# A change to a kernel

A Trainium2 kernel in raw Bass. Each change is traced through the code before it is run; then its result is given, and at the end why.

## The inputs

From the reference program:

~~~python
kernel_name = 'mk_metaformer_d1_conv_nchw384_r2_16ce35'
~~~

The reference program's inputs, by name, type and shape:

~~~text
x: float32 [16, 192, 32, 32]
L0_conv_temperature: float32 [8, 1, 1]
L0_conv_qkv_w: float32 [576, 192]
L0_conv_qkv_b: float32 [576]
L0_conv_proj_w: float32 [192, 192]
L0_conv_proj_b: float32 [192]
L0_ffn_gate_w: float32 [192, 4]
L0_ffn_gate_b: float32 [4]
L0_ffn_w1: float32 [4, 192, 768]
L0_ffn_b1: float32 [4, 768]
L0_ffn_w2: float32 [4, 768, 192]
L0_ffn_b2: float32 [4, 192]
~~~

## The kernel

This version passes the check below. Parts that the changes do not touch are left out, as marked.

~~~python
from contextlib import ExitStack
import concourse.bass as bass
from concourse import mybir
F32 = mybir.dt.float32
F16 = mybir.dt.float16
I32 = mybir.dt.int32
ALU = mybir.AluOpType
ACT = mybir.ActivationFunctionType
AX = mybir.AxisListType
B, C, NTOK = 16, 192, 1024
NH, HD = 8, 24
P = 128
HC = C // 2
NT = NTOK // P
# ... lines 15 to 23 stand in the diff
UNITS = NH * NT
PRING = 8
QRING = 2
LN1_EPS, LN2_EPS, NORM_EPS = 1e-6, 1e-5, 1e-12
MAGIC = 1597463007.0
PRODUCTS = [(0, 0, P), (1, 1, P), (2, 2, P), (0, 3, P), (1, 4, 64)]
class Steps:
    def __init__(self, eng, sem, base=0):
        self.eng, self.sem, self.base, self.n = eng, sem, base, 0
    def mark(self, ins):
        ins.then_inc(self.sem, 1)
        self.n += 1
        return self.n
    def wait(self, n):
        self.eng.wait_ge(self.sem, self.base + n)
    def now(self, ins):
        self.wait(self.mark(ins))
# ... lines 41 to 49 left out
def mean_and_var(eng, steps, stats, mean, var, t, eps, done=None):
# ... lines 51 to 54 left out
    steps.mark(eng.tensor_scalar(t, t, 0.5, 0.0, ALU.mult, ALU.add))
    steps.now(eng.tensor_scalar(var, var, 1.0 / C, eps, ALU.mult, ALU.add))
    steps.now(eng.tensor_tensor(t, t, t, ALU.mult))
    last = eng.tensor_tensor(var, var, t, ALU.add)
    if done is None:
# ... lines 60 to 65 stand in the diff
        out += [(k, r - lag) for lag, k in enumerate("abc") if 0 <= r - lag < NT]
    return out
ROUND0, ROUND = 13, 5
POST_SLOTS = [(1, 3, 4), (1, 3, 4)] + [(3, 4)] * (NT - 1)
def unit_jobs():
    post = iter(post_order())
    jobs = {u: [("x", u)] for u in range(NT)}
    jobs.update({u: [next(post)] for u in range(NT, ROUND0 - 1)})
    jobs[ROUND0 - 1] = [("n", 0)]
    for r in range(NT + 2):
        u = ROUND0 + ROUND * r
        jobs.update({u + v: [] for v in range(ROUND)})
        if r < NT:
# ... lines 79 to 94 stand in the diff
    return not isinstance(img, int) or img + 1 < B
def has_post(img):
    return not isinstance(img, int) or img >= 1
def jobs_at(img, u):
# ... lines 99 to 111 stand in the diff
        return ctx.enter_context(nc.semaphore(name))
    x_img = x.rearrange("b (k c) h w -> b c k (h w)", k=2)
    x1_img = x1_tokens.rearrange("(b t p) c -> b p t c", p=P, t=NT)
    ident = sb("ident", [P, P])
    ident16 = sb("ident16", [P, P], F16)
    w_qkv = sb("w_qkv", [P, 5, QKV], F16)
    w_proj = sb("w_proj", [HC, 2, C])
    bias_qkv = sb("bias_qkv", [P, QKV])
# ... lines 120 to 127 stand in the diff
    var = sb("var", [P, NT])
    rstd = sb("rstd", [P, NT])
    tmp8 = sb("tmp8", [P, NT])
# ... lines 131 to 144 stand in the diff
    o_rec = sb("o_rec", [P, NH])
    o_t = sb("o_t", [HC, 2, 2, P])
    x1 = sb("x1", [P, NT, C])
    flat = probs[:, :, :].rearrange("p r n -> p (r n)")
    w_src = flat[0:HC, 0:6 * 2 * C].rearrange("p (j c) -> p j c", j=6)
    p_src = flat[0:HC, 2304:2304 + 2 * C].rearrange("p (j c) -> p j c", j=2)
    w_f32 = flat[:, 3072:3072 + 3 * QKV].rearrange("p (s n) -> p s n", s=3)
    ps_s = ctx.enter_context(nc.psum_tensor("ps_s", [P, 2, 2, HALF], F32))
    ps_o = ctx.enter_context(nc.psum_tensor("ps_o", [P, 2, HALF], F32))
    ps_m = ctx.enter_context(nc.psum_tensor("ps_m", [P, 2, HALF], F32))
    s_const = sem("s_const")
    s_zero = sem("s_zero")
    s_x1_free = sem("s_x1_free")
    s_wload = sem("s_wload")
    s_bload = sem("s_bload")
# ... lines 160 to 165 stand in the diff
            wv = qkv_w.rearrange("(j r) c -> r j c", r=HC)
# ... lines 167 to 175 stand in the diff
            pool.memset(ident16[:, :], 0.0).then_inc(s_zero, 1)
            pool.wait_ge(s_zero, 2)
            for m in (ident, ident16):
                pool.affine_select(out=m[:, :], in_=m[:, :], compare_op=ALU.not_equal, fill=1.0, base=0,
                                   pattern=[[-1, P]], channel_multiplier=1).then_inc(s_const, 1)
            own = Steps(pool, s_const, 2)
            own.now(pool.memset(v_aug[:, :, :, :, HD:HD + 1], 1.0))
            own.now(pool.memset(v_aug[:, :, :, :, HD + 1:32], 0.0))
            pool.memset(x1[:, 0, 0:1], 0.0).then_inc(s_x1_free, 16)
        @block.tensor
        def _(pe):
            pe.wait_ge(s_const, 1)
            pe.wait_ge(s_wload, 48)
            n = 0
            for s, lo in ((0, 0), (1, P), (2, 64)):
                for j in range(6):
                    if n >= 2:
                        pe.wait_ge(s_wt_free, n - 1)
                    pe.transpose(ps_m[:, n % 2, 0:HC], w_src[:, j, lo:lo + P], ident[0:HC, 0:HC]).then_inc(s_wt, 1)
                    n += 1
            for k in range(2):
                for j in range(2):
                    pe.wait_ge(s_wt_free, n - 1)
                    pe.transpose(ps_m[0:HC, n % 2, 0:HC], p_src[:, j, k * HC:(k + 1) * HC],
                                 ident[0:HC, 0:HC]).then_inc(s_wt, 1)
                    n += 1
        @block.vector
        def _(dve):
            st = Steps(dve, s_setup)
            n = 0
            for s in range(3):
                for j in range(6):
                    dve.wait_ge(s_wt, n + 1)
                    dve.tensor_scalar(w_f32[:, s, j * HC:(j + 1) * HC], ps_m[:, n % 2, 0:HC], WSCALE, None,
                                      ALU.mult).then_inc(s_wt_free, 1)
                    n += 1
            for k in range(2):
                for j in range(2):
                    dve.wait_ge(s_wt, n + 1)
                    dve.tensor_copy(w_proj[:, k, j * HC:(j + 1) * HC],
                                    ps_m[0:HC, n % 2, 0:HC]).then_inc(s_wt_free, 1)
                    n += 1
            dve.wait_ge(s_wt_free, n)
            st.now(dve.tensor_copy(w_qkv[:, 0:3, :], w_f32))
            st.now(dve.tensor_tensor(w_qkv[:, 3, :], w_f32[:, 0, :], w_qkv[:, 0, :], ALU.subtract))
            st.now(dve.tensor_tensor(w_qkv[0:64, 4, :], w_f32[0:64, 1, :], w_qkv[0:64, 1, :], ALU.subtract))
            dve.wait_ge(s_bload, 48)
            st.now(dve.memset(minus_half[:, :], -0.5))
            st.now(dve.tensor_scalar(shift[:, 0, :], temps[:, :], -1.0, None, ALU.mult))
# ... lines 225 to 231 stand in the diff
    s_xn = sem("s_xn")
    s_qk = sem("s_qk")
    s_scores = sem("s_scores")
    s_probs = sem("s_probs")
# ... lines 236 to 240 left out
    s_res = sem("s_res")
    s_sumsq = sem("s_sumsq")
    s_inv = sem("s_inv")
    s_post = sem("s_post")
    def wait_taken(eng, img, job):
# ... lines 246 to 259 stand in the diff
    def scores(pe, img, par, u):
        g, m, j = u // (UNITS // 2), u % (UNITS // 2) // GH, u % GH
        h = g * GH + j
        if u == 0:
            last = jobs_of(img - 1)
            for kind in "qk":
                wait_taken(pe, img, last.index((kind, NT - 1)) - len(last))
# ... lines 267 to 274 stand in the diff
        g, m = p // (UNITS // 4), p % (UNITS // 4) // 2
        if f == 0:
            pe.wait_ge(s_probs, UNITS * img + 2 * p + 2)
        if p % (UNITS // 4) == 0 and not (isinstance(img, int) and img == 0 and g == 0):
            pe.wait_ge(s_o, 4 * img + 2 * g + f - 1)
        for u in (2 * p, 2 * p + 1):
            j = u % GH
            mm = pe.matmul(ps_o[32 * j:32 * j + 32, f, :], v_aug[:, par, m, g * GH + j, :],
                           probs[:, u % PRING, f * HALF:(f + 1) * HALF], start=(m == 0), stop=(m == NT - 1))
        mm.then_inc(s_pv, 1)
    def products(pe, out, slot, cols):
        for i, (c, w, rows) in enumerate(PRODUCTS):
            mm = pe.matmul(out, xn_t[0:rows, slot, c, :], w_qkv[0:rows, w, cols], start=(i == 0), stop=(i == 4))
# ... lines 288 to 295 stand in the diff
        if kind == "x":
            if t == 0:
                pe.wait_ge(s_x, 16 * (img + 2))
            for k in range(2):
                mm = pe.transpose(bank[:, k * HC:(k + 1) * HC], x_in[:, k, tile], ident[0:HC, 0:HC])
        elif kind == "n":
            pe.wait_ge(s_xn, npre + t + 1)
            b16 = bank.bitcast(F16)
            for k in range(3):
                mm = pe.transpose(b16[:, k * P:(k + 1) * P], xn_split[:, t % 2, k * P:(k + 1) * P], ident16[:, :])
        elif kind in "uv":
# ... lines 307 to 309 left out
            mm = products(pe, bank[:, 0:QCOLS], t % 2, slice(off, off + QCOLS))
        elif kind in "qk":
            if kind == "q":
                pe.wait_ge(s_qk, npre + t + 1)
            b16 = bank.bitcast(F16)
            for h in range(NH):
                mm = pe.transpose(b16[0:4 * HD, h * P:(h + 1) * P],
                                  qk_split[:, t % QRING, NH * "qk".index(kind) + h, :, :].rearrange("p a d -> p (a d)"),
                                  ident16[:, :])
        elif kind == "a":
            if t == 0:
                pe.wait_ge(s_o, 4 * img)
            for g in range(2):
                mm = pe.transpose(bank[:, g * P:(g + 1) * P], o_sb[:, 1 - par, g, tile], ident[:, :])
        elif kind == "b":
            wait_taken(pe, img, ("a", t))
            for k in range(2):
                mm = pe.transpose(bank[0:HC, k * P:(k + 1) * P], o_norm[:, t % 2, k * HC:(k + 1) * HC], ident[:, :])
        else:
            wait_taken(pe, img, ("b", t))
            for k in range(2):
                mm = pe.matmul(bank[:, 0:C], o_t[:, t % 2, k, :], w_proj[:, k, :], start=(k == 0), stop=(k == 1))
        mm.then_inc(s_job, 1)
    def pe_image(pe, img, par, attend=True):
# ... lines 334 to 344 left out
    def act_image(act, img, par, attend=True):
        n = 0
        for u in range(UNITS):
            if attend:
                act.wait_ge(s_scores, UNITS * img + u + 1)
                if not (isinstance(img, int) and UNITS * img + u < PRING):
                    act.wait_ge(s_pv, UNITS * img + 2 * ((u - PRING) // 2) + 2)
                h = u // (UNITS // 2) * GH + u % GH
# ... lines 353 to 366 stand in the diff
        dve.wait_ge(s_pv, UNITS * img + UNITS // 2 * (g + 1) - 1 + f)
# ... lines 368 to 375 stand in the diff
        nxt = 1 - par
        if kind == "x":
            if t == 0 and not (isinstance(img, int) and img == -1):
                dve.wait_ge(s_res, img + 1)
            dve.bn_stats(stats[:, t, :], bank[:, 0:C])
            dve.tensor_copy(x_tok[:, t, :], bank[:, 0:C]).then_inc(s_job_done, 1)
        elif kind == "u":
            dve.scalar_tensor_tensor(qk[:, t, :, :].rearrange("p h d -> p (h d)")[:, 0:QCOLS], bank[:, 0:QCOLS],
                                     1.0 / WSCALE, bias_qkv[:, 0:QCOLS], ALU.mult, ALU.add).then_inc(s_job_done, 1)
        elif kind == "v":
            dve.scalar_tensor_tensor(v_aug[:, nxt, t, :, 0:HD], bank[:, HC:HC + C].rearrange("p (h d) -> p h d", d=HD),
                                     1.0 / WSCALE, bias_qkv[:, 2 * C:QKV].rearrange("p (h d) -> p h d", d=HD),
# ... lines 388 to 395 stand in the diff
            post.now(dve.reciprocal(o_rec[:, :], o[:, :, HD]))
            dve.tensor_tensor(o_norm[:, t % 2, :].rearrange("p (h d) -> p h d", d=HD), o[:, :, 0:HD],
                              o_rec[:, :].unsqueeze(2).to_broadcast([P, NH, HD]), ALU.mult).then_inc(s_job_done, 1)
        elif kind == "b":
            dve.tensor_copy(o_t[:, t % 2, :, :].rearrange("p k n -> p (k n)"),
                            bank[0:HC, 0:2 * P]).then_inc(s_job_done, 1)
        else:
            if t == 0:
                dve.wait_ge(s_x1_free, 16 * img)
                if not has_pre(img):
                    dve.wait_ge(s_res, img)
            dve.tensor_tensor(x1[:, t, :], bank[:, 0:C], x_res[:, nxt, t, :], ALU.add).then_inc(s_job_done, 1)
    def split_rows(dve, img, t, pre):
        if t == 0:
            dve.wait_ge(s_rstd, img + 2)
        else:
            dve.wait_ge(s_xn, NT * (img + 1) + t)
# ... lines 413 to 417 left out
        dve.tensor_tensor(xn_split[:, t % 2, C:2 * C], xn[:, :], xn_split[:, t % 2, 0:C],
                          ALU.subtract).then_inc(s_xn, 1)
    def head_norms(dve, img, t, pre):
        wait_taken(dve, img, ("v", t))
        if not (isinstance(img, int) and img == -1 and t == 0):
            dve.wait_ge(s_sumsq, NT * (img + 1) + t)
        pre.now(dve.tensor_tensor(qk_sq[:, :, :], qk[:, t, :, :], qk[:, t, :, :], ALU.mult))
        dve.tensor_reduce(sumsq[:, t, :], qk_sq[:, :, :], AX.X, ALU.add).then_inc(s_sumsq, 1)
    def split_heads(dve, img, t, pre, part):
        q2, k2 = (qk[:, t, NH * i:NH * (i + 1), :].unsqueeze(2).to_broadcast([P, NH, 2, HD]) for i in range(2))
        qs, ks = (qk_split[:, t % QRING, NH * i:NH * (i + 1), :, :] for i in range(2))
        if part == 0:
            dve.wait_ge(s_inv, NT * (img + 1) + t + 1)
            pre.now(dve.scalar_tensor_tensor(qk[:, t, :, :],
                                             inv_norm[:, t, :].unsqueeze(2).to_broadcast([P, 2 * NH, HD]),
                                             1.0 / NORM_EPS, qk[:, t, :, :], ALU.min, ALU.mult))
        elif part == 1:
            if t >= QRING:
                wait_taken(dve, img, ("k", t - QRING))
            pre.mark(dve.tensor_copy(qs[:, :, 0:4:2, :], q2))
            pre.now(dve.tensor_copy(ks[:, :, 0:2, :], k2))
            pre.mark(dve.tensor_tensor(qs[:, :, 1:4:2, :], q2, qs[:, :, 0:4:2, :], ALU.subtract))
        else:
            dve.tensor_tensor(ks[:, :, 2:4, :], k2, ks[:, :, 0:2, :], ALU.subtract).then_inc(s_qk, 1)
    def pool_image(pool, img, par):
        pool.wait_ge(s_var, img + 2)
        pool.tensor_tensor(rstd[:, :], var[:, :], minus_half[:, 0:NT], ALU.pow).then_inc(s_rstd, 1)
        for t in range(NT):
            pool.wait_ge(s_sumsq, NT * (img + 1) + t + 1)
# ... lines 447 to 451 left out
        pool.tensor_tensor(x_res[:, 1 - par, :, :], x_tok[:, :, :],
                           bias_proj[:, :].unsqueeze(1).to_broadcast([P, NT, C]), ALU.add).then_inc(s_res, 1)
    def dve_image(dve, img, par, attend=True):
        n = 0
        pre = Steps(dve, s_pre, PRE_STEPS * (img + 1))
        post = Steps(dve, s_post, POST_STEPS * (img - 1))
        if has_pre(img) and not (isinstance(img, int) and img == -1):
            dve.wait_ge(s_xn, NT * (img + 1))
            dve.wait_ge(s_qk, NT * (img + 1))
        for u in range(UNITS):
            if u in (1, 2) and has_post(img):
                take_o(dve, img - 1, 1 - par, 1, u - 1)
# ... lines 464 to 472 stand in the diff
                    mean_and_var(dve, pre, stats, mean[:, :], var[:, :], tmp8[:, :], LN1_EPS, s_var)
                if u == ROUND0 - 2:
                    for t in range(2):
                        split_rows(dve, img, t, pre)
# ... lines 477 to 486 stand in the diff
            assert pre.n == PRE_STEPS, (pre.n, PRE_STEPS)
# ... lines 488 to 494 stand in the diff
                for k in range(2):
                    sp_image(sp, i * 2 + 1 + k)
            sp_image(sp, B - 1)
            sp_image(sp, B)
            sp.wait_ge(s_x1_free, 16 * (B + 1))
        @block.tensor
        def _(pe):
            pe_image(pe, -1, 1, attend=False)
            pe_image(pe, 0, 0)
            with pe.Fori(0, B // 2 - 1) as i:
                for k in range(2):
                    pe_image(pe, i * 2 + 1 + k, 1 - k)
            pe_image(pe, B - 1, 1)
            pe_image(pe, B, 0, attend=False)
        @block.scalar
        def _(act):
            act_image(act, -1, 1, attend=False)
            act_image(act, 0, 0)
            with act.Fori(0, B // 2 - 1) as i:
# ... lines 514 to 519 stand in the diff
            pool_image(pool, 0, 0)
            with pool.Fori(0, B // 2 - 1) as i:
                for k in range(2):
                    pool_image(pool, i * 2 + 1 + k, 1 - k)
        @block.vector
        def _(dve):
            dve_image(dve, -1, 1, attend=False)
            dve_image(dve, 0, 0)
            with dve.Fori(0, B // 2 - 1) as i:
                for k in range(2):
                    dve_image(dve, i * 2 + 1 + k, 1 - k)
            dve_image(dve, B - 1, 1)
            dve_image(dve, B, 0, attend=False)
BT = 4
BTOK = BT * P
NBLK = B * NTOK // BTOK
STEPS = NE * NK
# ... lines 537 to 543 stand in the diff
    post = not isinstance(blk, int) or blk >= 1
    pre = not isinstance(blk, int) or blk + 1 < NBLK
    jobs = []
    if post and F_AT <= n < F_AT + BT:
# ... lines 548 to 552 left out
    return jobs
def mlp_job_base(blk):
    if isinstance(blk, int) and blk <= 0:
        return (BT + 1) * (blk + 1)
# ... lines 557 to 563 stand in the diff
        return ctx.enter_context(nc.semaphore(name))
    x1_blk = x1_tokens.rearrange("(q t p) c -> q p t c", p=P, t=BT)
# ... lines 566 to 582 stand in the diff
    var = sb("m_var", [P, BT])
    rstd = sb("m_rstd", [P, BT])
    tmp4 = sb("m_tmp4", [P, BT])
# ... lines 586 to 600 left out
    gates_w = sb("gates_w", [P, 2, BT, NE])
    y_out = sb("y_out", [HC, 2, BTOK])
    ps_h = ctx.enter_context(nc.psum_tensor("ps_h", [P, HBUF, BTOK], F32))
# ... lines 604 to 644 stand in the diff
        def _(pool):
            pool.memset(ident[:, :], 0.0).then_inc(s_zero, 1)
            pool.memset(ident16[:, :], 0.0).then_inc(s_zero, 1)
            pool.memset(lower[:, :, :], 0.0).then_inc(s_zero, 1)
            pool.wait_ge(s_zero, 3)
            for m in (ident, ident16):
                pool.affine_select(out=m[:, :], in_=m[:, :], compare_op=ALU.not_equal, fill=1.0, base=0,
                                   pattern=[[-1, P]], channel_multiplier=1).then_inc(s_const, 1)
            own = Steps(pool, s_const, 2)
            for i in range(1, NE):
                own.now(pool.memset(lower[:, i, 0:i], 1.0))
            pool.memset(y_out[:, 0, 0:1], 0.0).then_inc(s_out, 16)
        @block.tensor
        def _(pe):
            pe.wait_ge(s_const, 1)
            pe.wait_ge(s_bl, 16 * 7)
            pe.transpose(ps_j[:, 0:NE * NK], stage_b[:, :], ident[0:NE * NK, 0:NE * NK]).then_inc(s_b1, 1)
# ... lines 662 to 677 stand in the diff
    s_w1 = sem("m_h")
    s_gelu = sem("m_gelu")
    s_h = sem("m_hsplit")
# ... lines 681 to 689 left out
    def sp_block(sp, blk, img, half):
        if not isinstance(blk, int) or blk >= 1:
            sp.wait_ge(s_job_done, mlp_job_base(blk) + BT)
            sp.dma_start(out_img[img][:, :, half * BTOK:(half + 1) * BTOK], y_out[:, :, :]).then_inc(s_out, 16)
        if not isinstance(blk, int) or blk + 2 < NBLK:
            nxt = blk + 2 if isinstance(blk, int) else (blk + 2) % NBLK
            sp.wait_ge(s_acc0, blk + 2)
            sp.dma_start(x1_in[:, :, :], x1_blk[nxt]).then_inc(s_x1, 16)
    def first_product(pe, blk, par, n):
# ... lines 699 to 703 left out
        for i, (c, w, rows) in enumerate(PRODUCTS):
            mm = pe.matmul(ps_h[:, n % HBUF, :], w1_sb[0:rows, e, w, k * P:(k + 1) * P], xn_t[0:rows, par, c, :],
                           start=(i == 0), stop=(i == 4))
        mm.then_inc(s_w1, 1)
    def second_product(pe, blk, n):
# ... lines 709 to 712 left out
        for t in range(BT):
            y = ps_y[:, e % 2, t // 2, (t % 2) * C:(t % 2 + 1) * C]
            tok = slice(t * P, (t + 1) * P)
            for i, (hp, wp) in enumerate(((0, 0), (0, 1), (1, 0))):
                mm = pe.matmul(y, h_split[:, n % HSPLIT, hp, tok], w2_sb[:, e, wp, k, :],
                               start=(k == 0 and i == 0 and t % 2 == 0), stop=(k == NK - 1 and i == 2),
                               skip_group_check=True)
        mm.then_inc(s_w2, 1)
    def pe_mlp_job(pe, blk, par, base, j, job):
        kind, t = job
        if not (first(blk) and j == 0):
            pe.wait_ge(s_job_done, base + j)
        if kind == "f":
            if t == 0:
                pe.wait_ge(s_acc, NE * blk)
            for k in range(2):
                mm = pe.transpose(ps_j[0:HC, k * P:(k + 1) * P], acc[:, 1 - par, t, k * HC:(k + 1) * HC], ident[:, :])
        elif kind == "n":
# ... lines 731 to 733 left out
            for k in range(3):
                mm = pe.transpose(b16[:, k * P:(k + 1) * P], xn_split[:, t, k * P:(k + 1) * P], ident16[:, :])
        else:
            for t in range(BT):
                for i, (c, w, rows) in enumerate(PRODUCTS):
                    mm = pe.matmul(ps_j[:, t * NE:(t + 1) * NE], xn_t[0:rows, 1 - par, c, t * P:(t + 1) * P],
                                   wg_sb[0:rows, w, :], start=(i == 0), stop=(i == 4))
        mm.then_inc(s_job, 1)
    def pe_block(pe, blk, par, main=True):
# ... lines 743 to 753 left out
    def act_block(act, blk, main=True):
        for n in range(STEPS):
            if main:
# ... lines 757 to 759 left out
                act.activation(h_split[:, n % HSPLIT, 0, :], ps_h[:, n % HBUF, :], ACT.Gelu, bias=bias1[:, n:n + 1],
                               scale=1.0 / WSCALE)
                if not (isinstance(blk, int) and STEPS * blk + n < HBUF):
                    act.wait_ge(s_h, STEPS * blk + n - HBUF + 1)
                act.activation(h_f32[:, n % HBUF, :], ps_h[:, n % HBUF, :], ACT.Gelu, bias=bias1[:, n:n + 1],
                               scale=1.0 / WSCALE).then_inc(s_gelu, 1)
# ... lines 766 to 775 left out
    def add_expert(dve, blk, par, e, own):
        dve.wait_ge(s_w2, STEPS * blk + (e + 1) * NK)
        for t in range(BT):
            ins = dve.scalar_tensor_tensor(acc[:, par, t, :], ps_y[:, e % 2, t // 2, (t % 2) * C:(t % 2 + 1) * C],
# ... lines 780 to 784 left out
    def mlp_dve_job(dve, blk, par, base, j, job, pre):
        kind, t = job
# ... lines 787 to 827 left out
    def start_acc(dve, blk, nxt, t, pre):
        src = x1_in[:, t, :]
        for e in range(NE):
            ins = dve.scalar_tensor_tensor(acc[:, nxt, t, :], bias2[:, e, :], gates[:, nxt, t, e:e + 1], src,
                                           ALU.mult, ALU.add)
            src = acc[:, nxt, t, :]
# ... lines 834 to 838 left out
    def dve_block(dve, blk, par, main=True):
# ... lines 840 to 842 left out
        nxt = 1 - par
        pre = Steps(dve, s_pre, MLP_PRE_STEPS * (blk + 1))
# ... lines 845 to 847 left out
        for n in range(STEPS):
# ... lines 849 to 852 left out
            if has_pre:
                if n == 3:
                    dve.wait_ge(s_x1, 16 * (blk + 2))
# ... lines 856 to 862 left out
                if n == 8:
                    if not first(blk):
                        dve.wait_ge(s_xn, blk + 1)
# ... lines 866 to 871 left out
                if n == 10:
                    dve.tensor_tensor(xn_split[:, :, C:2 * C], xn[:, :, :], xn_split[:, :, 0:C],
                                      ALU.subtract).then_inc(s_xn, 1)
# ... lines 875 to 877 left out
            if has_pre:
                if n == GATE_AT:
                    gate_weights(dve, blk, nxt, pre)
                if n in (18, 19, 21, 22):
                    start_acc(dve, blk, nxt, (18, 19, 21, 22).index(n), pre)
        if has_pre:
            assert pre.n == MLP_PRE_STEPS, pre.n
# ... lines 885 to 891 stand in the diff
                for k in range(2):
                    sp_block(sp, i * 2 + 1 + k, i, k)
            sp_block(sp, NBLK - 1, B - 1, 0)
            sp_block(sp, NBLK, B - 1, 1)
            sp.wait_ge(s_out, 16 * (NBLK + 1))
        @block.tensor
        def _(pe):
            pe_block(pe, -1, 1, main=False)
            pe_block(pe, 0, 0)
            with pe.Fori(0, NBLK // 2 - 1) as i:
                for k in range(2):
                    pe_block(pe, i * 2 + 1 + k, 1 - k)
            pe_block(pe, NBLK - 1, 1)
            pe_block(pe, NBLK, 0, main=False)
        @block.scalar
        def _(act):
            act_block(act, -1, main=False)
            act_block(act, 0)
            with act.Fori(0, NBLK // 2 - 1) as i:
                for k in range(2):
                    act_block(act, i * 2 + 1 + k)
            act_block(act, NBLK - 1)
        @block.gpsimd
        def _(pool):
            pool_block(pool, 0)
            with pool.Fori(0, NBLK // 2 - 1) as i:
                for k in range(2):
                    pool_block(pool, i * 2 + 1 + k)
            pool_block(pool, NBLK - 1)
        @block.vector
        def _(dve):
            dve_block(dve, -1, 1, main=False)
            dve_block(dve, 0, 0)
            with dve.Fori(0, NBLK // 2 - 1) as i:
                for k in range(2):
                    dve_block(dve, i * 2 + 1 + k, 1 - k)
            dve_block(dve, NBLK - 1, 1)
            dve_block(dve, NBLK, 0, main=False)
_INS = ['x', 'L0_conv_temperature', 'L0_conv_qkv_w', 'L0_conv_qkv_b', 'L0_conv_proj_w', 'L0_conv_proj_b',
        'L0_ffn_gate_w', 'L0_ffn_gate_b', 'L0_ffn_w1', 'L0_ffn_b1', 'L0_ffn_w2', 'L0_ffn_b2']
_OUTS = [((B, C, 32, 32), 'float32')]
# ... lines 933 to 942 stand in the diff
    from concourse.bass_utils import run_bass_kernel_spmd as _run
    nc = _bacc.Bacc("TRN2", target_bir_lowering=False, num_devices=1)
    arrays, args = {}, []
    for name in _INS:
        a = _np.ascontiguousarray(inputs[name])
        arrays[f"in_{name}_dram"] = a
        args.append(nc.dram_tensor(f"in_{name}_dram", a.shape, mybir.dt.from_np(a.dtype), kind="ExternalInput").ap())
    for i, (shape, dtype) in enumerate(_OUTS):
        dt = mybir.dt.from_np(_np.dtype(dtype))
        args.append(nc.dram_tensor(f"out_{i}_dram", shape, dt, kind="ExternalOutput").ap())
# ... lines 953 to 955 left out
~~~

## The check

Each version is built for the chip and then run in the instruction-level simulator with its race detector on. The run must end, and the outputs must be finite and agree with the reference within bounds. A version can fail by a data race, a semaphore race, a deadlock, NaN or inf, wrong values, a read of memory that it has not written, or a refusal by the build. The simulator fills memory that was never written with NaN and refuses most reads of bytes that still belong to an earlier tile.

## Change 1, to the kernel above

~~~diff
--- before.py
+++ after.py
@@ -15,9 +15,11 @@
 HALF = 512
 QKV = 3 * C
 QCOLS = QKV // 2
+WSCALE = 64.0
 NE, HID = 4, 4 * C
 NK = HID // P
-WSCALE = 64.0
+WPIECES = 5
+WUNIT = 12
 EXP_RANGE = 60.0
 KROWS = 4 * HD
 GH = NH // 2
@@ -60,6 +62,56 @@
         steps.now(last)
     else:
         last.then_inc(done, 1)
+class Mlp:
+    def __init__(self, nc, ctx):
+        def sb(name, shape, dt=F32):
+            return ctx.enter_context(nc.sbuf_tensor(name, shape, dt))
+        even = sb("even", [P, 2 * NH * NTOK], F16)
+        self.w1 = even[:, 0:NE * 5 * HID].rearrange("p (e s n) -> p e s n", e=NE, s=5)
+        self.stacks_even = even[0:KROWS, :].rearrange("p (a h n) -> p a h n", a=2, h=NH)
+        heads = sb("heads", [P, NE * 2 * NK * C], F16)
+        nqk = NT * 2 * C
+        self.w2 = heads[:, :].rearrange("p (e s k c) -> p e s k c", e=NE, s=2, k=NK)
+        self.qk = heads[:, 0:2 * nqk].bitcast(F32).rearrange("p (t h d) -> p t h d", t=NT, h=2 * NH)
+        self.qk_split = heads[:, 2 * nqk:2 * nqk + QRING * 8 * C].rearrange("p (r h a d) -> p r h a d", r=QRING, a=4, d=HD)
+        tokens = sb("tokens", [P, 2 * NTOK + NT * C])
+        self.stage1 = tokens[:, 0:3 * HID].rearrange("p (s n) -> p s n", s=3)
+        self.stage2 = tokens[:, 3 * HID:3 * HID + NK * C].rearrange("p (k c) -> p k c", k=NK)
+        self.x_in = tokens[0:HC, 0:2 * NTOK].rearrange("p (k n) -> p k n", k=2)
+        self.x_tok = tokens[:, 2 * NTOK:].rearrange("p (t c) -> p t c", t=NT)
+        self.stage_g = sb("stage_g", [P, 3, NE])
+        self.stage_b = sb("stage_b", [NE * NK, P])
+        self.bias2 = sb("bias2", [P, NE, C])
+        self.bias_g = sb("bias_g", [P, NE])
+        self.s_bl = ctx.enter_context(nc.semaphore("m_b_load"))
+        self.s_load = ctx.enter_context(nc.semaphore("m_w_load"))
+        self.s_split = ctx.enter_context(nc.semaphore("m_w_split"))
+    def load_small(self, dma, gate_w, gate_b, b1, b2):
+        for s, (lo, hi) in enumerate(((0, P), (P, C), (64, C))):
+            dma(self.stage_g[0:hi - lo, s, :], gate_w[lo:hi, :]).then_inc(self.s_bl, 16)
+        dma(self.stage_g[64:P, 1, :], gate_w[0:64, :]).then_inc(self.s_bl, 16)
+        dma(self.stage_b[:, :], b1.rearrange("e (k p) -> (e k) p", p=P)).then_inc(self.s_bl, 16)
+        dma(self.bias2[:, :, :], b2.rearrange("(a e) c -> a e c", a=1).to_broadcast([P, NE, C])).then_inc(self.s_bl, 16)
+        dma(self.bias_g[:, :], gate_b.rearrange("(a e) -> a e", a=1).to_broadcast([P, NE])).then_inc(self.s_bl, 16)
+    def load_expert(self, sp, e, w1, w2):
+        for s, (lo, hi, at) in enumerate(((0, P, 0), (P, C, 0), (64, C, 0))):
+            sp.dma_start(self.stage1[at:at + hi - lo, s, :], w1[e, lo:hi, :]).then_inc(self.s_load, 16)
+        sp.dma_start(self.stage1[64:P, 1, :], w1[e, 0:64, :]).then_inc(self.s_load, 16)
+        sp.dma_start(self.stage2[:, :, :], w2[e].rearrange("(k p) c -> p k c", p=P)).then_inc(self.s_load, 16)
+    def split_piece(self, dve, e, i):
+        w1, w2, a, b = self.w1, self.w2, self.stage1, self.stage2
+        if i == 0:
+            dve.wait_ge(self.s_load, 80 * (e + 1))
+        if i < 2:
+            dst, src = ((w1[:, e, 0:3, :], a[:, :, :]), (w2[:, e, 0, :, :], b[:, :, :]))[i]
+            dve.tensor_scalar(dst, src, WSCALE, None, ALU.mult).then_inc(self.s_split, 1)
+            return
+        if i == 2:
+            dve.wait_ge(self.s_split, WPIECES * e + 2)
+        src, hi, lo = ((a[:, 0, :], w1[:, e, 0, :], w1[:, e, 3, :]),
+                       (a[0:64, 1, :], w1[0:64, e, 1, :], w1[0:64, e, 4, :]),
+                       (b[:, :, :], w2[:, e, 0, :, :], w2[:, e, 1, :, :]))[i - 2]
+        dve.scalar_tensor_tensor(lo, src, WSCALE, hi, ALU.mult, ALU.subtract).then_inc(self.s_split, 1)
 def post_order():
     out = []
     for r in range(NT + 2):
@@ -79,16 +131,15 @@
             jobs[u].append(("u", r))
             jobs[u + 1].append(("v", r))
         if r >= 2:
-            jobs[u].append(("q", r - 2))
-            jobs[u + 2].append(("k", r - 2))
+            jobs[u + 1].append(("q", r - 2))
+            jobs[u + 3].append(("k", r - 2))
         if r + 1 < NT:
             jobs[u + 2].append(("n", r + 1))
         for v in POST_SLOTS[r] if r <= NT else ():
             jobs[u + v].append(next(post))
-    assert next(post, None) is None and jobs[ROUND0 + ROUND * (NT + 1) + 2][-1] == ("k", NT - 1)
+    assert next(post, None) is None and jobs[ROUND0 + ROUND * (NT + 1) + 3][-1] == ("k", NT - 1)
     return jobs
 JOBS = unit_jobs()
-ON_SCALAR = "kn"
 PRE_STEPS = 63
 POST_STEPS = 8
 def has_pre(img):
@@ -99,13 +150,19 @@
     return [(k, t) for k, t in JOBS.get(u, []) if (has_post(img) if k in "abc" else has_pre(img))]
 def jobs_of(img):
     return [j for u in range(UNITS) for j in jobs_at(img, u)]
-def count(jobs, scalar=None):
-    return sum(scalar is None or (k in ON_SCALAR) == scalar for k, _ in jobs)
+def on_scalar(img, kind):
+    if isinstance(img, int) and img == -1:
+        return kind in "qkn"
+    if isinstance(img, int) and img == B:
+        return kind == "b"
+    return kind in "qn"
+def count(img, jobs, scalar=None):
+    return sum(scalar is None or on_scalar(img, k) == scalar for k, _ in jobs)
 def jobs_before(img, scalar=None):
     if isinstance(img, int) and img <= 1 or isinstance(img, int) and img == B:
-        return sum(count(jobs_of(i), scalar) for i in range(-1, img))
-    return jobs_before(1, scalar) + count(jobs_of(2), scalar) * (img - 1)
-def attention_phase(nc, ctx, x, temp, qkv_w, qkv_b, proj_w, proj_b, x1_tokens):
+        return sum(count(i, jobs_of(i), scalar) for i in range(-1, img))
+    return jobs_before(1, scalar) + count(2, jobs_of(2), scalar) * (img - 1)
+def attention_phase(nc, ctx, mlp, mlp_args, x, temp, qkv_w, qkv_b, proj_w, proj_b, x1_tokens):
     def sb(name, shape, dt=F32):
         return ctx.enter_context(nc.sbuf_tensor(name, shape, dt))
     def sem(name):
@@ -120,8 +177,7 @@
     bias_proj = sb("bias_proj", [P, C])
     temps = sb("temps", [P, NH])
     shift = sb("shift", [P, 2, NH])
-    x_in = sb("x_in", [HC, 2, NTOK])
-    x_tok = sb("x_tok", [P, NT, C])
+    x_in, x_tok = mlp.x_in, mlp.x_tok
     x_res = sb("x_res", [P, 2, NT, C])
     stats = sb("stats", [P, NT, 6])
     mean = sb("mean", [P, NT])
@@ -131,14 +187,13 @@
     xn = sb("xn", [P, C])
     xn_split = sb("xn_split", [P, 2, 2 * C], F16)
     xn_t = sb("xn_t", [P, 2, 3, P], F16)
-    qk = sb("qk", [P, NT, 2 * NH, HD])
+    qk, qk_split = mlp.qk, mlp.qk_split
     qk_sq = sb("qk_sq", [P, 2 * NH, HD])
     sumsq = sb("sumsq", [P, NT, 2 * NH])
     inv_norm = sb("inv_norm", [P, NT, 2 * NH])
     minus_half = sb("minus_half", [P, 2 * NH])
-    qk_split = sb("qk_split", [P, QRING, 2 * NH, 4, HD], F16)
     v_aug = sb("v_aug", [P, 2, NT, NH, 32])
-    stacks = sb("stacks", [KROWS, 2, 2, NH, NTOK], F16)
+    stacks = [mlp.stacks_even, sb("stacks_odd", [KROWS, 2, NH, NTOK], F16)]
     probs = sb("probs", [P, PRING, NTOK])
     o_sb = sb("o_sb", [P, 2, 2, NTOK])
     o_norm = sb("o_norm", [P, 2, C])
@@ -160,6 +215,7 @@
     s_wt = sem("s_wt")
     s_wt_free = sem("s_wt_free")
     s_setup = sem("s_setup")
+    s_x = sem("s_x")
     with nc.Block() as block:
         @block.sync
         def _(sp):
@@ -167,9 +223,14 @@
             sp.dma_start(w_src[:, :, 0:C], wv).then_inc(s_wload, 16)
             sp.dma_start(w_src[:, :, C:2 * C], wv).then_inc(s_wload, 16)
             sp.dma_start(p_src, proj_w.rearrange("(j r) c -> r j c", r=HC)).then_inc(s_wload, 16)
+            sp.dma_start(x_in[:, :, :], x_img[0]).then_inc(s_x, 16)
             sp.dma_start(bias_qkv[:, :], qkv_b.rearrange("(a n) -> a n", a=1).to_broadcast([P, QKV])).then_inc(s_bload, 16)
             sp.dma_start(bias_proj[:, :], proj_b.rearrange("(a n) -> a n", a=1).to_broadcast([P, C])).then_inc(s_bload, 16)
             sp.dma_start(temps[:, :], temp.rearrange("h a b -> (a b) h").to_broadcast([P, NH])).then_inc(s_bload, 16)
+        @block.scalar
+        def _(act):
+            gate_w, gate_b, w1, b1, w2, b2 = mlp_args
+            mlp.load_small(act.dma_start, gate_w, gate_b, b1, b2)
         @block.gpsimd
         def _(pool):
             pool.memset(ident[:, :], 0.0).then_inc(s_zero, 1)
@@ -225,7 +286,6 @@
             st.now(dve.tensor_tensor(shift[:, 1, :], shift[:, 0, :], temps[:, :], ALU.max))
             st.now(dve.tensor_scalar(shift[:, 0, :], shift[:, 1, :], -EXP_RANGE, 0.0, ALU.add, ALU.max))
             st.now(dve.tensor_scalar(shift[:, 1, :], shift[:, 0, :], -1.0, None, ALU.mult))
-    s_x = sem("s_x")
     s_job = sem("s_job")
     s_job_done = sem("s_job_done")
     s_job_act = sem("s_job_act")
@@ -246,14 +306,26 @@
         n = job if isinstance(job, int) else jobs_of(img).index(job)
         if n < 0:
             img, n = img - 1, n + len(jobs_of(img - 1))
-        scalar = jobs_of(img)[n][0] in ON_SCALAR
+        scalar = on_scalar(img, jobs_of(img)[n][0])
         eng.wait_ge(s_job_act if scalar else s_job_done,
-                    jobs_before(img, scalar) + count(jobs_of(img)[:n + 1], scalar))
+                    jobs_before(img, scalar) + count(img, jobs_of(img)[:n + 1], scalar))
+    def job_bank(img, n):
+        if isinstance(img, int) and img == B and n % 6 >= 2:
+            return ps_s[:, (n % 6 - 2) // 2, n % 2, :]
+        return ps_m[:, n % 2, :]
     def sp_image(sp, img):
         if not isinstance(img, int) or img + 2 < B:
             sp.wait_ge(s_job, jobs_before(img) + jobs_of(img).index(("x", NT - 1)) + 1)
             nxt = img + 2 if isinstance(img, int) else (img + 2) % B
             sp.dma_start(x_in[:, :, :], x_img[nxt]).then_inc(s_x, 16)
+        if isinstance(img, int) and img == B - 1:
+            sp.wait_ge(s_job, jobs_before(B - 1))
+            sp.wait_ge(s_xn, NT * B)
+            sp.wait_ge(s_res, B)
+            for e in range(NE):
+                if e:
+                    sp.wait_ge(mlp.s_split, WPIECES * e)
+                mlp.load_expert(sp, e, mlp_args[2], mlp_args[4])
         if has_post(img):
             wait_taken(sp, img, ("c", NT - 1))
             sp.dma_start(x1_img[img - 1], x1[:, :, :]).then_inc(s_x1_free, 16)
@@ -267,8 +339,8 @@
         if not (isinstance(img, int) and UNITS * img + u < 2):
             pe.wait_ge(s_probs, UNITS * img + (u - 1))
         for f in range(2):
-            mm = pe.matmul(ps_s[:, u % 2, f, :], stacks[:, par, 1, h, m * P:(m + 1) * P],
-                           stacks[:, par, 0, h, f * HALF:(f + 1) * HALF], start=True, stop=True)
+            mm = pe.matmul(ps_s[:, u % 2, f, :], stacks[par][:, 1, h, m * P:(m + 1) * P],
+                           stacks[par][:, 0, h, f * HALF:(f + 1) * HALF], start=True, stop=True)
         mm.then_inc(s_scores, 1)
     def pv(pe, img, par, k):
         p, f = k // 2, k % 2
@@ -288,8 +360,13 @@
         return mm
     def pe_job(pe, img, par, n, job):
         kind, t = job
-        bank = ps_m[:, n % 2, :]
-        if not (isinstance(img, int) and img == -1 and n < 2):
+        bank = job_bank(img, n)
+        if isinstance(img, int) and img == B and n == 2:
+            pe.wait_ge(s_probs, UNITS * B)
+        elif isinstance(img, int) and img == B and n > 2:
+            if n >= 6:
+                wait_taken(pe, img, n - 6)
+        elif not (isinstance(img, int) and img == -1 and n < 2):
             wait_taken(pe, img, n - 2)
         tile = slice(t * P, (t + 1) * P)
         npre = NT * (img + 1)
@@ -353,14 +430,18 @@
                 act.activation(probs[:, u % PRING, :], ps_s[:, u % 2, :, :].rearrange("p f n -> p (f n)"),
                                ACT.Exp, bias=shift[:, 1, h:h + 1], scale=temps[:, h:h + 1]).then_inc(s_probs, 1)
             for kind, t in jobs_at(img, u):
-                if kind in ON_SCALAR:
+                scalar, bank = on_scalar(img, kind), job_bank(img, n)
+                if scalar:
                     act.wait_ge(s_job, jobs_before(img) + n + 1)
-                if kind == "n":
+                if scalar and kind == "n":
                     act.activation(xn_t[:, t % 2, :, :].rearrange("p k n -> p (k n)"),
-                                   ps_m[:, n % 2, :].bitcast(F16)[:, 0:3 * P], ACT.Copy).then_inc(s_job_act, 1)
-                elif kind in ON_SCALAR:
-                    act.activation(stacks[:, 1 - par, "qk".index(kind), :, t * P:(t + 1) * P],
-                                   ps_m[:, n % 2, :].bitcast(F16)[0:KROWS, :].rearrange("p (h n) -> p h n", h=NH),
+                                   bank.bitcast(F16)[:, 0:3 * P], ACT.Copy).then_inc(s_job_act, 1)
+                elif scalar and kind == "b":
+                    act.activation(o_t[:, t % 2, :, :].rearrange("p k n -> p (k n)"), bank[0:HC, 0:2 * P],
+                                   ACT.Copy).then_inc(s_job_act, 1)
+                elif scalar:
+                    act.activation(stacks[1 - par][:, "qk".index(kind), :, t * P:(t + 1) * P],
+                                   bank.bitcast(F16)[0:KROWS, :].rearrange("p (h n) -> p h n", h=NH),
                                    ACT.Copy).then_inc(s_job_act, 1)
                 n += 1
     def take_o(dve, img, par, g, f):
@@ -368,8 +449,8 @@
         dve.tensor_copy(o_sb[:, par, g, f * HALF:(f + 1) * HALF], ps_o[:, f, :]).then_inc(s_o, 1)
     def dve_job(dve, img, par, n, job, pre, post):
         kind, t = job
-        done = jobs_before(img, False) + count(jobs_of(img)[:n], False)
-        bank = ps_m[:, n % 2, :]
+        done = jobs_before(img, False) + count(img, jobs_of(img)[:n], False)
+        bank = job_bank(img, n)
         dve.wait_ge(s_job, jobs_before(img) + n + 1)
         if not (isinstance(img, int) and img == -1 and n == 0):
             dve.wait_ge(s_job_done, done)
@@ -388,8 +469,8 @@
                                      ALU.mult, ALU.add)
             dve.scalar_tensor_tensor(qk[:, t, :, :].rearrange("p h d -> p (h d)")[:, QCOLS:2 * C], bank[:, 0:HC],
                                      1.0 / WSCALE, bias_qkv[:, QCOLS:2 * C], ALU.mult, ALU.add).then_inc(s_job_done, 1)
-        elif kind == "q":
-            dve.tensor_copy(stacks[:, nxt, 0, :, t * P:(t + 1) * P],
+        elif kind in "qk":
+            dve.tensor_copy(stacks[nxt][:, "qk".index(kind), :, t * P:(t + 1) * P],
                             bank.bitcast(F16)[0:KROWS, :].rearrange("p (h n) -> p h n", h=NH)).then_inc(s_job_done, 1)
         elif kind == "a":
             o = bank[:, 0:2 * P].rearrange("p (h d) -> p h d", d=32)
@@ -464,9 +545,16 @@
             if u in (33, 34) and attend:
                 take_o(dve, img, par, 0, u - 33)
             for job in jobs_at(img, u):
-                if job[0] not in ON_SCALAR:
+                if not on_scalar(img, job[0]):
                     dve_job(dve, img, par, n, job, pre, post)
                 n += 1
+            if isinstance(img, int) and img == B - 1 and WUNIT <= u and (u % WUNIT) < WPIECES and u // WUNIT <= NE:
+                if u == WUNIT:
+                    dve.wait_ge(s_probs, UNITS * (B - 1))
+                    dve.wait_ge(s_sumsq, NT * B)
+                    dve.wait_ge(s_qk, NT * B)
+                    dve.wait_ge(s_job, jobs_before(B - 1))
+                mlp.split_piece(dve, u // WUNIT - 1, u % WUNIT)
             if has_pre(img):
                 if u == NT:
                     wait_taken(dve, img, ("x", NT - 1))
@@ -477,10 +565,10 @@
                 r, v = divmod(u - ROUND0, ROUND)
                 if v == 1 and 0 <= r < NT:
                     head_norms(dve, img, r, pre)
-                if v == 2 and 0 <= r and r + 2 < NT:
+                if v in (0, 2, 3) and 0 < r <= NT:
+                    split_heads(dve, img, r - 1, pre, (0, 2, 3).index(v))
+                if v == 4 and 0 <= r and r + 2 < NT:
                     split_rows(dve, img, r + 2, pre)
-                if v in (0, 3, 4) and 0 < r <= NT:
-                    split_heads(dve, img, r - 1, pre, (0, 3, 4).index(v))
         if has_post(img):
             assert post.n == POST_STEPS, post.n
         if has_pre(img):
@@ -488,7 +576,6 @@
     with nc.Block() as block:
         @block.sync
         def _(sp):
-            sp.dma_start(x_in[:, :, :], x_img[0]).then_inc(s_x, 16)
             sp_image(sp, -1)
             sp_image(sp, 0)
             with sp.Fori(0, B // 2 - 1) as i:
@@ -514,6 +601,7 @@
                 for k in range(2):
                     act_image(act, i * 2 + 1 + k, 1 - k)
             act_image(act, B - 1, 1)
+            act_image(act, B, 0, attend=False)
         @block.gpsimd
         def _(pool):
             pool_image(pool, -1, 1)
@@ -537,7 +625,6 @@
 LAG = 2
 HBUF, HSPLIT = 3, 4
 MLP_PRE_STEPS = 59
-SPLIT_STEPS = 3
 F_AT, N_AT, G_AT = 4, 11, 15
 EXP_AT, GATE_AT = 16, 17
 def mlp_jobs_at(blk, n):
@@ -557,7 +644,7 @@
     if isinstance(blk, int) and blk == NBLK:
         return mlp_job_base(blk - 1) + BT
     return 2 * (BT + 1) + (2 * BT + 1) * (blk - 1)
-def mlp_phase(nc, ctx, x1_tokens, gate_w, gate_b, w1, b1, w2, b2, out):
+def mlp_phase(nc, ctx, mlp, x1_tokens, out):
     def sb(name, shape, dt=F32):
         return ctx.enter_context(nc.sbuf_tensor(name, shape, dt))
     def sem(name):
@@ -566,17 +653,11 @@
     out_img = out.rearrange("b (k c) h w -> b c k (h w)", k=2)
     ident = sb("m_ident", [P, P])
     ident16 = sb("m_ident16", [P, P], F16)
-    w1_sb = sb("w1_sb", [P, NE, 5, HID], F16)
-    w2_sb = sb("w2_sb", [P, NE, 2, NK, C], F16)
+    w1_sb, w2_sb = mlp.w1, mlp.w2
     wg_sb = sb("wg_sb", [P, 5, NE], F16)
     bias1 = sb("bias1", [P, NE * NK])
-    bias2 = sb("bias2", [P, NE, C])
-    bias_g = sb("bias_g", [P, NE])
+    bias2, bias_g, stage_g, stage_b = mlp.bias2, mlp.bias_g, mlp.stage_g, mlp.stage_b
     lower = sb("lower", [P, NE, NE])
-    stage1 = sb("stage1", [P, 2, 3, HID])
-    stage2 = sb("stage2", [P, 2, NK, C])
-    stage_g = sb("stage_g", [P, 3, NE])
-    stage_b = sb("stage_b", [NE * NK, P])
     x1_in = sb("x1_in", [P, BT, C])
     stats = sb("m_stats", [P, BT, 6])
     mean = sb("m_mean", [P, BT])
@@ -604,41 +685,20 @@
     ps_y = ctx.enter_context(nc.psum_tensor("ps_y", [P, 2, 2, 512], F32))
     ps_j = ctx.enter_context(nc.psum_tensor("ps_j", [P, 512], F32))
     s_zero, s_const = sem("m_zero"), sem("m_const")
-    s_wl = [sem(f"m_w1_load{e}") for e in range(2)]
-    s_bl = sem("m_b_load")
+    s_bl = mlp.s_bl
     s_b1 = sem("m_b1")
     s_hi = sem("m_hi")
+    s_x1 = sem("m_x1")
     s_setup = sem("m_setup")
     s_out = sem("m_out")
-    def weight_parts(e):
-        a, b = stage1[:, e % 2, :, :], stage2[:, e % 2, :, :]
-        return [(a[:, 0, :], w1_sb[:, e, 0, :], w1_sb[:, e, 3, :]),
-                (a[0:64, 1, :], w1_sb[0:64, e, 1, :], w1_sb[0:64, e, 4, :]),
-                (b, w2_sb[:, e, 0, :, :], w2_sb[:, e, 1, :, :])]
     gate_parts = [(stage_g[:, 0, :], wg_sb[:, 0, :], wg_sb[:, 3, :]),
                   (stage_g[0:64, 1, :], wg_sb[0:64, 1, :], wg_sb[0:64, 4, :])]
     with nc.Block() as block:
         @block.sync
         def _(sp):
-            for e in range(NE):
-                if e >= 2:
-                    sp.wait_ge(s_setup, SPLIT_STEPS * (e - 1))
-                for s, (lo, hi, at) in enumerate(((0, P, 0), (P, C, 0), (64, C, 0))):
-                    sp.dma_start(stage1[at:at + hi - lo, e % 2, s, :], w1[e, lo:hi, :]).then_inc(s_wl[e % 2], 16)
-                sp.dma_start(stage1[64:P, e % 2, 1, :], w1[e, 0:64, :]).then_inc(s_wl[e % 2], 16)
-                sp.dma_start(stage2[:, e % 2, :, :], w2[e].rearrange("(k p) c -> p k c", p=P)).then_inc(s_wl[e % 2], 16)
+            sp.dma_start(x1_in[:, :, :], x1_blk[0]).then_inc(s_x1, 16)
         @block.scalar
         def _(act):
-            for s, (lo, hi) in enumerate(((0, P), (P, C), (64, C))):
-                act.dma_start(stage_g[0:hi - lo, s, :], gate_w[lo:hi, :]).then_inc(s_bl, 16)
-            act.dma_start(stage_g[64:P, 1, :], gate_w[0:64, :]).then_inc(s_bl, 16)
-            act.dma_start(stage_b[:, :], b1.rearrange("e (k p) -> (e k) p", p=P)).then_inc(s_bl, 16)
-            act.dma_start(bias2[:, :, :], b2.rearrange("(a e) c -> a e c", a=1).to_broadcast([P, NE, C])).then_inc(s_bl, 16)
-            act.dma_start(bias_g[:, :], gate_b.rearrange("(a e) -> a e", a=1).to_broadcast([P, NE])).then_inc(s_bl, 16)
-            for e in range(NE):
-                act.wait_ge(s_wl[e % 2], 80 * (e // 2 + 1))
-                act.activation(w1_sb[:, e, 0:3, :], stage1[:, e % 2, :, :], ACT.Copy, scale=WSCALE)
-                act.activation(w2_sb[:, e, 0, :, :], stage2[:, e % 2, :, :], ACT.Copy, scale=WSCALE).then_inc(s_hi, 1)
             act.wait_ge(s_bl, 16 * 7)
             act.activation(wg_sb[:, 0:3, :], stage_g[:, :, :], ACT.Copy, scale=WSCALE).then_inc(s_hi, 1)
         @block.gpsimd
@@ -662,16 +722,11 @@
         @block.vector
         def _(dve):
             st = Steps(dve, s_setup)
-            for e in range(NE):
-                dve.wait_ge(s_hi, e + 1)
-                for a, hi, lo in weight_parts(e):
-                    st.mark(dve.scalar_tensor_tensor(lo, a, WSCALE, hi, ALU.mult, ALU.subtract))
-            dve.wait_ge(s_hi, NE + 1)
+            dve.wait_ge(s_hi, 1)
             for a, hi, lo in gate_parts:
                 st.mark(dve.scalar_tensor_tensor(lo, a, WSCALE, hi, ALU.mult, ALU.subtract))
             dve.wait_ge(s_b1, 1)
             dve.tensor_copy(bias1[:, :], ps_j[:, 0:NE * NK])
-    s_x1 = sem("m_x1")
     s_job = sem("m_job")
     s_job_done = sem("m_job_done")
     s_xn = sem("m_xn")
@@ -885,7 +940,6 @@
     with nc.Block() as block:
         @block.sync
         def _(sp):
-            sp.dma_start(x1_in[:, :, :], x1_blk[0]).then_inc(s_x1, 16)
             sp_block(sp, -1, 0, 0)
             sp_block(sp, 0, 0, 0)
             with sp.Fori(0, NBLK // 2 - 1) as i:
@@ -933,10 +987,13 @@
 def metaformer_block(nc, x, temp, qkv_w, qkv_b, proj_w, proj_b, gate_w, gate_b, w1, b1, w2, b2, out, x1_tokens=None):
     if x1_tokens is None:
         x1_tokens = nc.dram_tensor("x1_tokens", [B * NTOK, C], F32, kind="Internal").ap()
-    with ExitStack() as ctx:
-        attention_phase(nc, ctx, x, temp, qkv_w, qkv_b, proj_w, proj_b, x1_tokens)
-    with ExitStack() as ctx:
-        mlp_phase(nc, ctx, x1_tokens, gate_w, gate_b, w1, b1, w2, b2, out)
+    mlp_args = (gate_w, gate_b, w1, b1, w2, b2)
+    with ExitStack() as both:
+        mlp = Mlp(nc, both)
+        with ExitStack() as ctx:
+            attention_phase(nc, ctx, mlp, mlp_args, x, temp, qkv_w, qkv_b, proj_w, proj_b, x1_tokens)
+        with ExitStack() as ctx:
+            mlp_phase(nc, ctx, mlp, x1_tokens, out)
 def kernel(**inputs):
     import numpy as _np
     import concourse.bacc as _bacc
~~~

### Trace

1. Hunks, in order.
- Constants WPIECES=5 and WUNIT=12 are added.
- `Mlp` makes `even`, `heads` and `tokens`, with views laid over attention buffers, plus small staging tiles and three semaphores.
- `unit_jobs` moves q to u+1 and k to u+3.
- `on_scalar`, `count` and `jobs_before` become per image.
- `x_in`, `x_tok`, `qk`, `qk_split` and even `stacks` become views.
- `s_x` and the first x load move into block 1, where ACT also issues the small loads.
- `job_bank` spreads image B over `ps_s`.
- `sp_image` at B-1 loads experts, and DVE splits them.
- ACT takes "b" in image B, DVE takes "k" in images 0 to 14.
- `split_rows` and `split_heads` move slots.
- The MLP setup loses its weight loads.

2. View sizes. `w1` needs 4·5·768 = 15360 halfwords of `even`'s 16384. `heads` has 4·2·6·192 = 9216. `qk` takes 6144 of them and `qk_split` 2·8·192 = 3072, which ends exactly at 9216. `tokens` has 2048+1536 = 3584 words. `stage1` covers 0 to 2304 and `stage2` 2304 to 3456. `x_in` covers words 0 to 2048 on partitions 0 to 95, so it lies wholly under `stage1`.

3. Space. `Mlp` is 32768+18432+14336+3072+512+48+16 = 69184 bytes. The attention tiles, taken from the printed shapes and code, come to about 138400: stacks_odd 32768, probs 32768, v_aug 16384, o_sb 16384, x_res 12288, x1 6144, w_qkv 5760 and the small ones. The total is about 207600 of about 212,800, leaving roughly 5.2 KB. It fits.

4. Job counts. Do waits by count still name the right job? Image -1 puts q, k, n on ACT; images 0 to 14 put q, n there; image B puts b there. `jobs_before(1)` sums images -1 and 0 individually, and later ones add `count(2, ...)`. For a symbolic image 1, `wait_taken` looks back to image 0 with image 2's list. The last jobs are ("q",7) at u=59 and ("k",7) at u=61, and the last post job is at u=57, so the tails agree. `s_job_done` is incremented only by DVE and `s_job_act` only by ACT. Counts hold.

5. Moved slots. For t=r-1, `split_heads` runs at v=0, 2, 3 of round r=t+1; q_t is at round t+2, v=1, and PE waits `s_qk >= npre+t+1`. Part 1 with t=2 runs at round 3, v=2 and waits ("k",0), which was DVE's own job at round 2, v=3. It is earlier in program order. `split_rows` for r+2 at v=4 precedes ("n", r+2) at round r+1, v=2. No cycle.

6. DVE "k" writes. It writes `stacks[1-par]`, last read by the previous image's scores. The k transpose follows those matmuls on PE, and the Trainium skill's TensorE page says matmuls complete in program order, so the `s_job` wait covers the reads.

7. Image B banks. n=0,1 use `ps_m` after `wait_taken(n-2)`; image 15 has 24 jobs, so parity lines up. n=2 waits `s_probs >= 1024`, the last reader of `ps_s`; n=3,4,5 follow it on PE. From n=6 `wait_taken(n-6)` covers the same bank. For `o_t`, b_t comes after c_{t-2} in `post_order`, and ACT's `s_job` wait includes it. `o_norm` is guarded likewise, since a_t follows b_{t-2}. Closed.

8. DVE weight writes in image 15. Image 15 uses par 1, so its scores read `stacks_odd`. `even` was last read by image 14; `dve.wait_ge(s_probs, UNITS * (B - 1))` = 960 covers that. `heads` readers on PE are covered by `s_job >= jobs_before(15)`. Piece units: u=12..16 is e=0, 24..28 e=1, 36..40 e=2, 48..52 e=3; u=60 gives 5 > NE and stops.

9. Expert handshake. Each expert makes five DMAs, 80 counts, and SP waits `s_split >= 5e` before the next. DVE waits 80(e+1), so the full count is needed each time. Piece 2 waits 5e+2 for both high halves. The `c` jobs of image 15 need `s_x1_free >= 240`, which is met by image 14's store, issued before the expert loads. Image B's need 256, met after e=3 is loaded, which needs only split 15. No deadlock.

10. Who wrote `tokens` before the first expert load? SP at B-1 waits `s_job`, `s_xn` (128) and `s_res` (16). These cover PE reads of `x_in` and reads of `x_tok`. Writers of `x_in` are DMAs in `sp_image`: `if not isinstance(img, int) or img + 2 < B`. The Fori has i=0..6, so images 1 to 14 are symbolic and the guard is always true. At image 14, `nxt = (img + 2) % B` = 0, so x_img[0] is loaded into `x_in` again, as a 17th load.

11. Does anything wait for that 17th load? The first load plus images -1..13 make 16 loads, `s_x` = 256. PE waits `16 * (img + 2)`, whose largest value is 256 at img=14. Image 15 has no "x" job. The value 272 is awaited by no printed line. The load is issued after image 14's ("x",7) transpose, so no `s_job`, `s_xn` or `s_res` count depends on its completion.

12. Next on the same queue comes `load_expert(sp, 0, ...)`, writing `stage1` words 0 to 2304, over the same bytes on partitions 0 to 95. The Trainium skill's DMA page says two DMAs through the same engine or queue are not ordered in their writes, and only the completion semaphore gives order. Thus the stray x write and the w1 write have nothing between them. DVE's read of `stage1` after `s_load >= 80` is not ordered with it by any wait on `s_x` either. Formerly `x_in` was a private tile, so the surplus load overwrote nothing that mattered.

13. Would the values go wrong? The surplus load starts early in image 14 and the expert load waits for all of image 14's jobs, so in time it lands long before. Values likely stay right; the fault would be visible to a happens-before detector.

14. Rest. The MLP setup now waits `s_hi >= 1` with one increment, and `s_bl` totals 7·16. `x1_in`'s load follows SP's wait on all stores. Nothing further.

15. Forecast: the unawaited wrapped load of `x_in` against the first expert's `stage1` load is the one fault found, a write-write race present on every schedule. The doubt is whether the detector counts DMAs of one queue as ordered; then the version would pass.

Verdict before the run: it fails with a data race (chance of passing: 35 in 100).

### Result

The version failed with a data race.

~~~text
RaceCondition: Single-core race (core 0)
WRITE(tokens) without proper synchronization with prior op WRITE(tokens) that updates s_x to 272, but this WRITE only waited on s_x >= 256. Both are SDMA packets (numbered per (queue, engine) ring, over the whole run, in the order their producers registered them): prior is packets on HWDGE queue of SP (qSPDynamicHW) engines 0,1,2,3,4,5,6,7,8,9,10,11,12,13,14,15 (#35 on engine 0); current is packets on HWDGE queue of SP (qSPDynamicHW) engines 0,1,2,3,4,5,6,7,8,9,10,11,12,13,14,15 (#37 on engine 0): the two DMAs spray these bytes over their engines differently (or the simulator does not know whi [cut]
Prior Instruction I-261 :  SP DMACopy out=[dt.float32@tokens_set:[[3584, 96], [1024, 2], [1, 1024]], R64[SP_bcreg0_lo:SP_bcreg0_hi]] in=[dt.float32@in_x_dram_set:R[SP_tmp_259][[1024, 96], [98304, 2], [1, 1024]], R64[SP_bcreg0_lo:SP_bcreg0_hi]] queue=qSPDynamicHW mode=Copy oob_is_err=True cce_op=AluOpType.bypass single_packet=False ant_dge_precooked=True  update:S[s_x]+=16
Current Instruction I-277 :  SP DMACopy wait:S[s_res]>=16 out=[dt.float32@tokens_set:[[3584, 128], [1, 768]]] in=[dt.float32@in_L0_ffn_w1_dram_set:[[768, 128], [1, 768]]] queue=qSPDynamicHW mode=Copy oob_is_err=True cce_op=AluOpType.bypass single_packet=False ant_dge_precooked=True  update:S[m_w_load]+=16
~~~

## Trying a fix

Steps 10 to 12 found this fault: I-261 is the wrapped `x_in` load raising `s_x` to 272, I-277 the first `stage1` load, and the known `s_x` count stops at 256. The expert branch must wait for 16 * (B + 1) before overwriting `tokens`.

~~~diff
--- before.py
+++ after.py
@@ -323,4 +323,5 @@
             sp.wait_ge(s_xn, NT * B)
             sp.wait_ge(s_res, B)
+            sp.wait_ge(s_x, 16 * (B + 1))
             for e in range(NE):
                 if e:
~~~

The prologue load, images -1 and 0, and images 1 to 14 make 17 loads, so 272 is reachable before SP enters image B-1, and the full count means the wrapped write has landed. All expert loads follow it, and DVE's reads follow through `s_load`. No space or cycle is added. The doubt is a second fault behind this one, in the left-out lines or the image B banks. Chance of passing: 82 in 100.

The patched version passed the check.

The pass confirms that waiting for the surplus load closes the reported race and that no second fault fails the check; the patched version was not run on a chip. It cures the fault and adds one needed order: SP holds the expert loads until load 17 has landed, giving up only their possible overlap with it. The unused load stays. Leaving it out at image 14 would be another place to mend.

## Why change 1 failed

The deciding rule is from the Trainium skill's DMA page: running on the same queue or engine does not order two DMAs' writes; the completion semaphore does.

In the passing kernel the surplus load hit a private `x_in`, which no later load in that phase wrote, so nothing else in that phase had to wait for its completion.

On a chip nothing guarantees the order either, though load 17 is issued early in image 14, so actual damage looks unlikely; not run.

The trace in hindsight. The forecast was right, by the real cause, and steps 10 to 12 decided it.

Step 5 is false in one place: it says ("k",0) "was DVE's own job". That holds for images 0 to 14; in image -1 `on_scalar` returns `kind in "qkn"`, so ACT does it, and DVE's wait there is on `s_job_act`. The job still comes earlier, at unit 26 against unit 30.

Step 12 is also wrong in saying that `load_expert(sp, 0, ...)` comes "next on the same queue": `sp_image` at image 14 issues its x1 store between the two loads; step 9 itself puts that store before the expert loads. The store does not wait for load 17 and orders nothing between the two loads, so the conclusion is unchanged.

The result settles the doubt in step 15: the checker does not count these two SP DMAs as ordered. Since the patched version passed, step 3's conclusion that the tiles fit and the no-deadlock reading of step 9 also stand. Step 13's guess about values in the failing version was not tested, since the race ended that run.

To carry over. When a private DMA destination becomes a view of a shared buffer, count every load into it, including a wrapped surplus prefetch in a symbolic loop, and check that some wait reaches the last increment before the next writer of those bytes.
